# A change to a kernel

A Trainium2 kernel in raw Bass. Each change is traced through the code before it is run; then its result is given, and at the end why.

## The inputs

From the reference program:

~~~python
kernel_name = 'mk_gps_d1_gnn_r32_a1e355'
~~~

The reference program's inputs, by name, type and shape:

~~~text
x: float32 [3125, 256]
src: int32 [50000]
dst: int32 [50000]
edge_weight: float32 [50000]
L0_gnn_W: float32 [512, 256]
L0_gnn_b: float32 [256]
L0_mix_w_qkv: float32 [768, 256, 5]
L0_mix_bn_gamma: float32 [768]
L0_mix_bn_beta: float32 [768]
L0_mix_w_dw: float32 [768, 1, 5]
L0_mix_w_pw: float32 [768, 32, 1]
L0_mix_w_res: float32 [256, 512, 1]
L0_mix_b_res: float32 [256]
L0_ffn_Wr: float32 [256, 8]
L0_ffn_br: float32 [8]
L0_ffn_ln_g: float32 [8, 256]
L0_ffn_ln_b: float32 [8, 256]
L0_ffn_W1: float32 [8, 256, 1024]
L0_ffn_b1: float32 [8, 1024]
L0_ffn_W2: float32 [8, 1024, 256]
L0_ffn_b2: float32 [8, 256]
~~~

## The kernel

This version passes the check below. Parts that the changes do not touch are left out, as marked.

~~~python
from contextlib import ExitStack
import numpy as np
import concourse.bass as bass
from concourse import mybir
ALU = mybir.AluOpType
ACT = mybir.ActivationFunctionType
AX = mybir.AxisListType.X
F32 = mybir.dt.float32
BF16 = mybir.dt.bfloat16
I32 = mybir.dt.int32
ds = bass.ds
N, C, E = 3125, 256, 50000
T = 125
NT = N // T
EC = E // T
EB = 416
assert EB >= (E + NT * 127) // 128
Q3 = 768
OC = Q3 // 128
NG = 16
TC = 500
NE, H = 8, 1024
TB = (2 * N + NE * 127) // 128
ROUND = 12582912.0
CEIL = 127.0 / 128 - 0.5 + 1.0 / 256
FLOOR = -0.5 + 1.0 / 256
LN_EPS = 1e-5
MAXNORM = float(np.float32(1.0 - 1e-5))
REACH = float(np.arctanh(np.float64(MAXNORM)))
MIN_NORM = 1e-15
ATT_EPS = 1e-15
GR = 16
def need(eng, sem, count):
    if isinstance(count, int) and count <= 0:
        return
    eng.wait_ge(sem, count)
def over(eng, count, ring, body, ahead=0, peel=1):
    last = (count - ahead) // ring
    for t in range(min(peel * ring, count)):
        body(t, t % ring, t // ring)
    if last > peel:
        with eng.Fori(peel, last) as i:
            for s in range(ring):
                body(i * ring + s, s, i)
    for t in range(max(peel, last) * ring, count):
        body(t, t % ring, t // ring)
def build(nc, io):
    with ExitStack() as ctx:
        def sb(name, shape, dt=F32):
            return ctx.enter_context(nc.sbuf_tensor(name, shape, dt))
        def sem(name):
            return ctx.enter_context(nc.semaphore(name))
        A = sb("arena_a", [128, OC * N])
        CC = sb("arena_c", [128, 4 * N + GR * C])
        D = sb("arena_d", [128, 4 * H])
        ED = sb("arena_e", [128, 4 * H])
        X = sb("x", [128, NT, C])
        node = sb("node", [128, 4 * C])
# ... lines 59 to 62 left out
        HC = A[:, :].rearrange("p (j n) -> p j n", j=OC)
        W1 = A[:, 0:NE * 2 * H].rearrange("p (e k h) -> p e k h", e=NE, k=2)
        b2s = A[0:3, NE * 2 * H:NE * 2 * H + NE * C // 2].bitcast(BF16).rearrange("p (e c) -> p e c", e=NE)
        XNT = CC[:, 0:2 * N].rearrange("p (k n) -> p k n", k=2)
        S = CC[:, 2 * N:4 * N]
        HT = S.rearrange("p (k n) -> p k n", k=2)
        SUP = HT
        R = CC[:, 4 * N:]
        ring = R.rearrange("p (g c) -> p g c", g=GR)
        W2 = CC[:, 0:NE * 8 * C].rearrange("p (e k c) -> p e k c", e=NE, k=8)
        def cutter(area):
            at = [0]
            def cut(n, dt=F32):
                a = area[:, at[0]:at[0] + n]
                at[0] += n
                return a if dt == F32 else a.bitcast(dt)
            return cut
        cut = cutter(small)
        iota, ident, tri, ones = [cut(128) for _ in range(4)]
        pcol = cut(1)
# ... lines 83 to 88 left out
        gcol = cut(2)
        bcol = cut(2)
        b1T = cut(8 * NE).rearrange("p (j e) -> p j e", j=8)
        b1c = [cut(8) for _ in range(2)]
        ones3 = cut(64, BF16)
        (rstd, s1, nrm, sq_h, sq_s, cc_, epsc, o2, f2, tmpa, tmpb, tmpc, rstd2, wgt1,
         wgt2) = [cut(NT)[0:T, :] for _ in range(15)]
        stats = cut(NT * 6)[0:T, :].rearrange("p (t k) -> p t k", t=NT)
        mv = cut(NT * 2)[0:T, :].rearrange("p (t k) -> p t k", t=NT)
        mean_, var_ = mv[:, :, 0], mv[:, :, 1]
        cut = cutter(ED)
# ... lines 100 to 106 left out
        zero = S[:, 0:1792]
        cut = cutter(S[:, 1792:])
# ... lines 109 to 115 left out
        cut = cutter(D)
        wq = cut(2 * Q3).rearrange("p (k c) -> p k c", k=2)
        bd = cut(OC * 128).rearrange("p (j c) -> p j c", j=OC)
        wres = cut(4 * C).rearrange("p (k c) -> p k c", k=4)
        bres = cut(C)[0:T, :]
        cut = cutter(sb("bn", [128, 50 * OC]))
        dw, gamma, beta, bna, bnb, bnt = [cut(OC) for _ in range(6)]
        bst = cut(42 * OC).rearrange("p (j i k) -> p j i k", j=OC, i=7)
        bmv = cut(2 * OC).rearrange("p (j k) -> p j k", j=OC)
        cut = cutter(R)
# ... lines 126 to 129 left out
        cut = cutter(S)
# ... lines 131 to 135 left out
        cut = cutter(D)
        bhi, bmid, blo = [cut(C // 2, BF16)[0:NE, :] for _ in range(3)]
        gnnW = cut(4 * C).rearrange("p (k c) -> p k c", k=4)
        zT = [cut(2 * T).rearrange("p (k n) -> p k n", k=2) for _ in range(2)]
        sel = [cut(T) for _ in range(4)]
        cut = cutter(D)
        gel = [cut(H) for _ in range(2)]
        W1b = [a.rearrange("p (k h) -> p k h", k=2) for a in (D[:, 2 * H:4 * H], ED[:, 0:2 * H])]
        xsb = [node[:, C * s:C * s + C] for s in range(4)]
        xb = [a[0:T, :] for a in xsb]
        cut = cutter(R)
        gst = [cut(2 * T).rearrange("p (k n) -> p k n", k=2) for _ in range(4)]
        cut = cutter(A[:, NE * (2 * H + C // 2):])
        xeT = [cut(2 * 128).rearrange("p (k n) -> p k n", k=2) for _ in range(2)]
        ysb = [cut(C) for _ in range(2)]
        cut = cutter(ED)
        lg, oh1, oh2, cand, t1, t2 = [cut(200)[0:T, :].rearrange("p (t e) -> p t e", t=NT) for _ in range(6)]
        msum, tot, cs, pos = [cut(200)[0:T, :] for _ in range(4)]
        m1, m2, i1, i2, e21, den1 = [cut(NT)[0:T, :] for _ in range(6)]
        sl = cut(2 * NT)[0:T, :].rearrange("p (t c) -> p t c", t=NT)
        bexp, bend, adj8 = [cut(NE)[0:T, :] for _ in range(3)]
        bcmp = cut(TB * NE)[0:1, :].rearrange("p (b e) -> p b e", b=TB)
        brow = cut(TB)[0:1, :]
        slots = sb("slots", [128, NT, 2], I32)
        tix = sb("tix", [128, 4, 2], I32)
        expert_row = sb("expert_row", [128, TB], I32)
        ps = ctx.enter_context(nc.psum_tensor("ps", [128, 8, 512], F32))
        psf = ps[:, :, :].rearrange("p b n -> p (b n)")
        ld_edges, ld_x, ld_w, ld_bd = sem("ld_edges"), sem("ld_x"), sem("ld_w"), sem("ld_bd")
        zeroed = sem("zeroed")
        filled = sem("filled")
# ... lines 167 to 169 left out
        row_out = sem("row_out")
        act_go = sem("act_go")
        st_done, mix_added, m_gb = sem("stats_done"), sem("mixing_added"), sem("m_gb")
# ... lines 173 to 179 left out
        staged, go = sem("edge_staged"), sem("pool_go")
# ... lines 181 to 191 left out
        n_st, n_mm, n_v = sem("node_staged"), sem("node_mm"), sem("node_v")
        z_ready, z_tr, z_T, z_lg = sem("z_ready"), sem("z_tr"), sem("z_T"), sem("z_lg")
        routed, prefixed = sem("routed"), sem("prefixed")
        tok_slots = sem("token_slots_ready")
        t_st = sem("token_staged")
        ts = [sem(f"token_scattered{k}") for k in range(8)]
        w1_in, w2_in, b_in, b_split, b3_in = sem("w1_in"), sem("w2_in"), sem("b_in"), sem("b_split"), sem("b3_in")
        xs_in = [sem(f"xs_in{k}") for k in range(4)]
        m_xt, m_xe, m_g1, m_ge, m_g2, m_y = [sem("m_" + n) for n in ("xt", "xe", "g1", "ge", "g2", "y")]
        m_w1, dve_go = sem("m_w1"), sem("dve_go")
        ys_out = [sem(f"ys_stored{k}") for k in range(2)]
        ys_all = sem("ys_all")
        c_ix = sem("combine_index")
        cg = [sem(f"combine_gathered{k}") for k in range(8)]
        c_v = sem("combined")
        out_st = [sem(f"out_stored{k}") for k in range(4)]
        block = ctx.enter_context(nc.Block())
        @block.sync
        def _(sp):
# ... lines 211 to 227 left out
            for a in range(4):
                sp.dma_start(bd[32 * a:32 * a + 32, :, 32 * a:32 * a + 32],
                             io["w_pwT"].rearrange("k (j a c) -> k j a c", j=OC, a=4)[:, :, a, :]).then_inc(ld_bd, 16)
            sp.dma_start(io["rec_d"].rearrange("(p j) f -> p (j f)", p=128), zero[:, 0:EB * 4]).then_inc(filled, 16)
            per = TB * C // 8
            xs_fill = io["xs_d"].rearrange("(p j) f -> p (j f)", p=128)
            for k in range(8):
                sp.dma_start(xs_fill[:, k * per:(k + 1) * per], zero[:, 0:per]).then_inc(filled, 16)
            sp.wait_ge(etile_ready, 1)
            sp.dma_start(tile_row[0:1, :], etile_i).then_inc(tile_row_in, 16)
            xn_t = io["xn_d"].rearrange("(t p) c -> p t c", p=T)
            def store_xn(t, s, r):
                need(sp, xn_ready, t + 1)
                sp.dma_start(xn_t[:, ds(t, 1), :], xnb[s].unsqueeze(1)).then_inc(xn_store[s], 16)
            over(sp, NT, 2, store_xn)
            for k in range(16):
# ... lines 244 to 251 left out
            for i, part in enumerate((bhi, bmid, blo)):
                sp.dma_start(b2s[i:i + 1, :, :], part).then_inc(b3_in, 16)
            sp.wait_ge(n_mm, NT)
            for e in range(NE):
                sp.dma_start(W2[:, e, :, :], io["W2"][e].rearrange("(k p) c -> p k c", p=128)).then_inc(w2_in, 16)
            for k in range(8):
                sp.wait_ge(ts[k], 16 * len(range(k // 2, NT, 4)))
            xs_b = io["xs_d"].rearrange("(b p) c -> p b c", p=128)
            ys_b = io["ys_d"].rearrange("(b p) c -> p b c", p=128)
            for b in range(3):
                sp.dma_start(xsb[b], xs_b[:, b, :]).then_inc(xs_in[b], 16)
            def experts_io(b, s, r):
                if not isinstance(b, int) or b + 3 < TB:
                    need(sp, m_xt, b)
                    sp.dma_start(xsb[(s + 3) % 4].unsqueeze(1), xs_b[:, ds(b + 3, 1), :]).then_inc(xs_in[(s + 3) % 4], 16)
                need(sp, m_y, b + 1)
                sp.dma_start(ys_b[:, ds(b, 1), :], ysb[s % 2].unsqueeze(1)).then_inc(ys_out[s % 2], 16)
            over(sp, TB, 4, experts_io, ahead=3)
            for k in range(2):
                sp.wait_ge(ys_out[k], 16 * (TB // 2))
            sp.sem_inc(ys_all, 1)
            out_t = io["out"].rearrange("(t p) c -> p t c", p=T)
            def store_out(t, s, r):
                need(sp, c_v, 2 * (t + 1))
                sp.dma_start(out_t[:, ds(t, 1), :], xb[s].unsqueeze(1)).then_inc(out_st[s], 16)
            over(sp, NT, 4, store_out)
            for s in range(4):
                sp.wait_ge(out_st[s], 16 * len(range(s, NT, 4)))
        @block.gpsimd
        def _(pool):
            nc.gpsimd.iota(iota, [[1, 128]], base=0, channel_multiplier=0,
                           allow_small_or_imprecise_dtypes=True).then_inc(pool_c, 1)
            nc.gpsimd.iota(pcol, [[0, 1]], base=0, channel_multiplier=1,
                           allow_small_or_imprecise_dtypes=True).then_inc(pool_c, 1)
            nc.gpsimd.iota(jcol, [[1, 4]], base=0, channel_multiplier=4,
                           allow_small_or_imprecise_dtypes=True).then_inc(pool_c, 1)
            pool.wait_ge(slots_ready, 1)
            pool.wait_ge(rec_ready, 3)
            pool.wait_ge(filled, 16 * 9)
            def stage_edges(u, h, r):
                for k in range(8):
                    need(pool, sc[8 * h + k], r * 16)
                nc.gpsimd.tensor_copy(stage_i[0:T, h, :], slot_i[0:T, ds(u * 8, 8)]).then_inc(staged, 1)
                nc.gpsimd.tensor_copy(stage_r[0:T, h, :, :], rec[0:T, ds(u * 8, 8), :]).then_inc(staged, 1)
                need(pool, staged, 2 * (u + 1))
                pool.sem_inc(go, 1)
                for k in range(8):
                    pool.indirect_dma_start(io["rec_d"], bass.IndirectOffsetOnAxis(stage_i[0:T, h, k:k + 1], 0),
                                            stage_r[0:T, h, k, :], None).then_inc(sc[8 * h + k], 16)
            over(pool, EC // 8, 2, stage_edges)
            for k in range(2):
                pool.wait_ge(xn_store[k], 16 * len(range(k, NT, 2)))
            pool.wait_ge(recs_in, 16)
            pool.wait_ge(p2_ft, NT)
            def gather_edges(u, h, r):
                need(pool, g_mm, 8 * u - 8)
                nc.gpsimd.tensor_copy(gix[:, h, :], recs[:, ds(u * 8, 8), 0:1].rearrange("p j f -> p (j f)")).then_inc(gix_ready, 1)
                need(pool, gix_ready, u + 1)
                pool.sem_inc(go, 1)
                for k in range(8):
                    pool.indirect_dma_start(ring[:, 8 * h + k, :], None, io["xn_d"],
                                            bass.IndirectOffsetOnAxis(gix[:, h, k:k + 1], 0)).then_inc(gth[8 * h + k], 16)
            over(pool, EB // 8, 2, gather_edges)
            pool.wait_ge(tok_slots, 1)
            def scatter_tokens(t, s, r):
                need(pool, t_st, 2 * (t + 1))
                pool.sem_inc(go, 1)
                for c in range(2):
                    pool.indirect_dma_start(io["xs_d"], bass.IndirectOffsetOnAxis(tix[0:T, s, c:c + 1], 0),
                                            xb[s], None).then_inc(ts[2 * s + c], 16)
            over(pool, NT, 4, scatter_tokens)
            pool.wait_ge(ys_all, 1)
            def gather_tokens(t, s, r):
                need(pool, c_v, 2 * (t - 3))
                nc.gpsimd.tensor_copy(tix[0:T, s, :], slots[0:T, ds(t, 1), :].rearrange("p a b -> p (a b)")).then_inc(c_ix, 1)
                need(pool, c_ix, t + 1)
                pool.sem_inc(go, 1)
                for c in range(2):
                    pool.indirect_dma_start(gel[c][0:T, C * s:C * s + C], None, io["ys_d"],
                                            bass.IndirectOffsetOnAxis(tix[0:T, s, c:c + 1], 0)).then_inc(cg[2 * s + c], 16)
            over(pool, NT, 4, gather_tokens)
        @block.tensor
        def _(pe):
            pe.wait_ge(e_cnt, 1)
            nc.tensor.matmul(ps[0:T, 6, 0:NT], tri[0:T, 0:T], ecnt, start=True, stop=True)
            nc.tensor.matmul(ps[0:T, 7, 0:NT], ones[0:T, 0:T], ecnt, start=True, stop=True).then_inc(e_pre, 1)
            def transposes(t, s, r):
                need(pe, h_ready, t + 1)
# ... lines 340 to 366 left out
            def pass1(t, s, r):
                need(pe, p1_st, t + 1)
                need(pe, p1_sq, 2 * (t - 1))
                channels(s, hst[s]).then_inc(p1_mm, 1)
# ... lines 371 to 415 left out
            def logits(t, s):
                need(pe, z_T, t + 1)
                for k in range(2):
                    mm = nc.tensor.matmul(ps[0:T, 7, ds(t * NE, NE)], zT[s][:, k, :], Wr[:, k, :], start=(k == 0), stop=(k == 1))
                mm.then_inc(z_lg, 1)
            def token_transposes(t, s, r):
                need(pe, z_ready, t + 1)
                need(pe, z_T, t - 1)
                for k in range(2):
                    mm = nc.tensor.transpose(ps[:, s, 128 * k:128 * k + T], xb[s][:, 128 * k:128 * k + 128], ident[0:T, 0:T])
                mm.then_inc(z_tr, 1)
                if not isinstance(t, int) or t >= 1:
                    logits(t - 1, 1 - s)
            over(pe, NT, 2, token_transposes)
            logits(NT - 1, (NT - 1) % 2)
            pe.wait_ge(routed, 1)
            nc.tensor.matmul(ps[0:T, 0, 0:200], tri[0:T, 0:T], msum, start=True, stop=True)
            nc.tensor.matmul(ps[0:T, 1, 0:200], ones[0:T, 0:T], msum, start=True, stop=True).then_inc(prefixed, 1)
            pe.wait_ge(w1_in, 16 * NE)
            pe.wait_ge(w2_in, 16 * NE)
            pe.wait_ge(b3_in, 48)
            pe.wait_ge(tok_slots, 1)
            def ex_x(b, s, r):
                pe.wait_ge(xs_in[s], 16 * (r + 1))
                need(pe, m_xe, 2 * b)
                for k in range(2):
# ... lines 442 to 461 left out
            def expert_of(b):
                return pe.value_load(expert_row[0:1, ds(b, 1)], min_val=0, max_val=NE - 1)
# ... lines 464 to 473 left out
        def _(act):
            act.wait_ge(row_in, 1)
            nc.scalar.activation(nrm, tmpa, ACT.Sqrt).then_inc(row_out, 1)
            act.wait_ge(row_in, 2)
            nc.scalar.activation(tmpb, tmpa, ACT.Sqrt).then_inc(row_out, 1)
            act.wait_ge(row_in, 3)
            nc.scalar.activation(tmpc, tmpa, ACT.Ln).then_inc(row_out, 1)
            act.wait_ge(filled, 16 * 9)
            act.wait_ge(rec_ready, 3)
            act.wait_ge(tile_row_in, 16)
            def tp_out(t, s, r):
                need(act, tp_done, t + 1)
                act.sem_inc(act_go, 1)
                nc.scalar.activation(XNT[:, :, ds(t * T, T)], ps[:, s, 0:256].rearrange("p (k n) -> p k n", k=2)[:, :, 0:T],
                                     ACT.Copy).then_inc(tp_evac, 1)
                nc.scalar.activation(HT[:, :, ds(t * T, T)], ps[:, s, 256:512].rearrange("p (k n) -> p k n", k=2)[:, :, 0:T],
                                     ACT.Copy).then_inc(tp_evac, 1)
            over(act, NT, 2, tp_out)
            def project_out(i, n):
                for j in range(OC):
                    need(act, qk_mm, OC * i + j + 1)
                    act.sem_inc(act_go, 1)
                    nc.scalar.activation(HC[:, j, ds(i * TC, n)], ps[:, j, 0:n], ACT.Copy).then_inc(qk_act, 1)
# ... lines 497 to 527 left out
            def mix_store(t, s):
                need(act, p2_ft, t + 1)
                act.sem_inc(act_go, 1)
                nc.scalar.activation(HC[0:T, 0:4, ds(t * T, C // 4)], ps[0:T, 6 + s, 0:C].rearrange("p (q c) -> p q c", q=4), ACT.Copy).then_inc(p2_out, 1)
# ... lines 532 to 562 left out
            act.wait_ge(row_in, 7)
            nc.scalar.activation(tmpb, tmpa, ACT.Sqrt).then_inc(row_out, 1)
            act.wait_ge(row_in, 8)
            nc.scalar.activation(tmpb, tmpa, ACT.Sqrt).then_inc(row_out, 1)
            def z_copy(t, s, r):
                need(act, z_tr, t + 1)
                need(act, z_lg, t - 1)
                act.sem_inc(act_go, 1)
                nc.scalar.activation(zT[s], ps[:, s, 0:256].rearrange("p (k n) -> p k n", k=2)[:, :, 0:T], ACT.Copy).then_inc(z_T, 1)
            over(act, NT, 2, z_copy)
            act.wait_ge(row_in, 9)
            nc.scalar.activation(e21, e21, ACT.Exp).then_inc(row_out, 1)
            def gelu(b, s, r):
                need(act, m_g1, b + 1)
                need(act, m_gb, 3 * (b + 1))
                need(act, m_g2, b - 1)
                for j in range(8):
                    ins = nc.scalar.activation(gel[s][:, 128 * j:128 * j + 128],
                                               psf[:, 1024 * s + 128 * j:1024 * s + 128 * j + 128], ACT.Gelu,
                                               bias=b1c[s][:, j:j + 1])
                ins.then_inc(m_ge, 1)
                if not isinstance(b, int) or b >= 1:
                    y_copy(b - 1, 1 - s, r + s - 1)
            def y_copy(b, s, r):
                need(act, m_g2, b + 1)
                need(act, ys_out[s], 16 * r)
                nc.scalar.activation(ysb[s], ps[:, 4 + s, 0:C], ACT.Copy).then_inc(m_y, 1)
            over(act, TB, 2, gelu, peel=2)
            y_copy(TB - 1, (TB - 1) % 2, (TB - 1) // 2)
        @block.vector
        def _(v):
            V = nc.vector
            count = [0]
            def chain(ins):
                count[0] += 1
                ins.then_inc(dve_step, 1)
                v.wait_ge(dve_step, count[0])
            V.memset(zero, 0.0).then_inc(zeroed, 1)
# ... lines 601 to 649 left out
            def layer_stats(t, s, r):
                V.bn_stats(stats[:, ds(t, 1), :].rearrange("p a k -> p (a k)"),
                           X[0:T, ds(t, 1), :].rearrange("p a c -> p (a c)")).then_inc(st_done, 1)
            def layer_aggr():
                for t in range(NT):
                    last = V.bn_aggr(mv[:, t, :], stats[:, t, :])
                return last
# ... lines 657 to 691 left out
            def project_stats(i, n):
                for j in range(OC):
                    need(v, qk_act, OC * i + j + 1)
                    V.bn_stats(bst[:, j, ds(i, 1), :].rearrange("p a k -> p (a k)"), HC[:, j, ds(i * TC, n)]).then_inc(qk_dve, 1)
# ... lines 696 to 715 left out
            def stage1(t, s, r):
                need(v, p1_mm, t - 1)
                V.tensor_copy(hst[s], HC[:, :, ds(t * T, T)]).then_inc(p1_st, 1)
# ... lines 719 to 729 left out
            chain(V.tensor_tensor(cc_, tmpa, tmpb, ALU.mult))
            chain(V.reciprocal(epsc, cc_))
            chain(V.tensor_scalar(epsc, epsc, ATT_EPS, None, ALU.mult))
            v.wait_ge(filled, 16 * 9)
            def stage2(t, s):
                need(v, p2_mm, t - 1)
                V.tensor_copy(hst[s], HC[:, :, ds(t * T, T)]).then_inc(p2_st, 1)
# ... lines 737 to 767 left out
            def project_bias(t, s, r):
                f = HC[0:T, 0:4, ds(t * T, C // 4)]
                V.scalar_tensor_tensor(f, f, cc_[:, ds(t, 1)], bres4, ALU.mult, ALU.add).then_inc(ft_ready, 1)
# ... lines 771 to 780 left out
            def add_mixing(t, s, r):
                xt = X4[:, ds(t, 1), :, :].rearrange("p a q c -> p (a q) c")
                V.scalar_tensor_tensor(xt, HC[0:T, 0:4, ds(t * T, C // 4)], tmpb[:, ds(t, 1)], xt,
                                       ALU.mult, ALU.add).then_inc(mix_added, 1)
# ... lines 785 to 795 left out
            def select(b, s):
                need(v, g_mm, b - 3)
                V.tensor_scalar(sel[s], iota[:, 0:T], recs[:, ds(b, 1), 1:2].rearrange("p a f -> p (a f)"),
                                recs[:, ds(b, 1), 2:3].rearrange("p a f -> p (a f)"), ALU.is_equal, ALU.mult).then_inc(selm, 1)
# ... lines 800 to 815 left out
            def stage_nodes(t, s):
                need(v, n_mm, t - 1)
                V.tensor_copy(gst[s], XNT[:, :, ds(t * T, T)]).then_inc(n_st, 1)
                V.tensor_copy(gst[2 + s], SUP[:, :, ds(t * T, T)]).then_inc(n_st, 1)
# ... lines 820 to 833 left out
            V.tensor_scalar(tmpa, var_, LN_EPS, None, ALU.add).then_inc(row_in, 1)
            v.wait_ge(row_out, 9)
            chain(V.reciprocal(rstd, tmpb))
            chain(V.tensor_tensor(tmpa, var_, rstd, ALU.mult))
            chain(V.tensor_tensor(tmpa, tmpa, rstd, ALU.mult))
            V.tensor_scalar(tmpa, tmpa, LN_EPS, None, ALU.add).then_inc(row_in, 1)
            v.wait_ge(row_out, 10)
            chain(V.reciprocal(rstd2, tmpb))
            chain(V.tensor_tensor(rstd2, rstd2, rstd, ALU.mult))
            def normalise2(t, s, r):
                need(v, z_tr, t - 1)
                V.tensor_scalar(xb[s], X[0:T, ds(t, 1), :].rearrange("p a c -> p (a c)"), mean_[:, ds(t, 1)],
                                rstd[:, ds(t, 1)], ALU.subtract, ALU.mult).then_inc(z_ready, 1)
            over(v, NT, 2, normalise2)
            v.wait_ge(z_lg, NT)
            chain(V.tensor_tensor(lg, ps[0:T, 7, 0:NT * NE].rearrange("p (t e) -> p t e", t=NT),
                                  br[0:T, :].unsqueeze(1).to_broadcast([T, NT, NE]), ALU.add))
# ... lines 851 to 880 left out
            chain(V.tensor_tensor(t2, cand, oh2, ALU.mult))
            V.tensor_reduce(sl[:, :, 0], t1, AX, ALU.add)
            chain(V.tensor_reduce(sl[:, :, 1], t2, AX, ALU.add))
            chain(V.tensor_copy(slots[0:T, :, :], sl))
            chain(V.tensor_tensor(bcmp, iota[0:1, 0:TB].unsqueeze(2).to_broadcast([1, TB, NE]),
                                  bend[0:1, :].unsqueeze(1).to_broadcast([1, TB, NE]), ALU.is_ge))
            chain(V.tensor_reduce(brow, bcmp, AX, ALU.add))
            chain(V.tensor_scalar(expert_row[0:1, :], brow, NE - 1.0, None, ALU.min))
            v.wait_ge(row_out, 11)
            chain(V.tensor_scalar(den1, e21, 1.0, None, ALU.add))
            chain(V.reciprocal(wgt1, den1))
            chain(V.tensor_tensor(wgt2, wgt1, e21, ALU.mult))
            v.sem_inc(tok_slots, 1)
            def stage_tokens(t, s, r):
                for c in range(2):
                    need(v, ts[2 * s + c], 16 * r)
                V.tensor_copy(tix[0:T, s, :], slots[0:T, ds(t, 1), :].rearrange("p a b -> p (a b)")).then_inc(t_st, 1)
                V.tensor_scalar(xb[s], X[0:T, ds(t, 1), :].rearrange("p a c -> p (a c)"), mean_[:, ds(t, 1)],
                                rstd2[:, ds(t, 1)], ALU.subtract, ALU.mult).then_inc(t_st, 1)
            over(v, NT, 4, stage_tokens)
            def expert_in(b, s):
                e = v.value_load(expert_row[0:1, ds(b, 1)], min_val=0, max_val=NE - 1)
                need(v, m_g1, b - 1)
                need(v, m_ge, b - 1)
                need(v, m_xe, 2 * b)
                v.sem_inc(dve_go, 1)
                V.tensor_copy(W1b[s], W1[:, ds(e, 1), :, :].rearrange("p e k h -> p (e k) h")).then_inc(m_w1, 1)
                V.tensor_copy(gcol, lng[:, :, ds(e, 1)].rearrange("p k e -> p (k e)")).then_inc(m_gb, 1)
                V.tensor_copy(bcol, lnb[:, :, ds(e, 1)].rearrange("p k e -> p (k e)")).then_inc(m_gb, 1)
                V.tensor_copy(b1c[s], b1T[:, :, ds(e, 1)].rearrange("p k e -> p (k e)")).then_inc(m_gb, 1)
                need(v, m_xt, b + 1)
                need(v, m_gb, 3 * (b + 1))
                for k in range(2):
                    V.tensor_scalar(xeT[s][:, k, :], ps[:, 6, 128 * k:128 * k + 128], gcol[:, k:k + 1],
                                    bcol[:, k:k + 1], ALU.mult, ALU.add).then_inc(m_xe, 1)
            v.wait_ge(w1_in, 16 * NE)
            expert_in(0, 0)
            def expert_v(b, s, r):
                if not isinstance(b, int) or b + 1 < TB:
                    expert_in(b + 1, 1 - s)
            over(v, TB, 2, expert_v, ahead=1)
            def combine(t, s, r):
                v.wait_ge(cg[2 * s], 16 * (r + 1))
                need(v, out_st[s], 16 * r)
                V.scalar_tensor_tensor(xb[s], gel[0][0:T, C * s:C * s + C], wgt1[:, ds(t, 1)],
                                       X[0:T, ds(t, 1), :].rearrange("p a c -> p (a c)"), ALU.mult, ALU.add).then_inc(c_v, 1)
                v.wait_ge(cg[2 * s + 1], 16 * (r + 1))
                need(v, c_v, 2 * t + 1)
                V.scalar_tensor_tensor(xb[s], gel[1][0:T, C * s:C * s + C], wgt2[:, ds(t, 1)], xb[s],
                                       ALU.mult, ALU.add).then_inc(c_v, 1)
            over(v, NT, 4, combine)
INPUTS = ["x", "src", "dst", "edge_weight", "gnn_W", "gnn_b", "w_qT", "bn_gamma", "bn_beta", "w_dw", "w_pwT",
          "w_resT", "b_res", "Wr", "br", "ln_gT", "ln_bT", "W1", "b1T", "W2", "b2"]
def kernel(x, src, dst, edge_weight, L0_gnn_W, L0_gnn_b, L0_mix_w_qkv, L0_mix_bn_gamma, L0_mix_bn_beta,
           L0_mix_w_dw, L0_mix_w_pw, L0_mix_w_res, L0_mix_b_res, L0_ffn_Wr, L0_ffn_br, L0_ffn_ln_g,
           L0_ffn_ln_b, L0_ffn_W1, L0_ffn_b1, L0_ffn_W2, L0_ffn_b2):
    import concourse.bacc as bacc
    from concourse.bass_utils import run_bass_kernel_spmd
    def by_chunk(a):
        return np.asarray(a).reshape(OC, 128).T
    values = [x, src, dst, edge_weight, L0_gnn_W, L0_gnn_b, np.asarray(L0_mix_w_qkv)[:, :, 2].T,
              by_chunk(L0_mix_bn_gamma), by_chunk(L0_mix_bn_beta), by_chunk(np.asarray(L0_mix_w_dw)[:, 0, 2]), np.asarray(L0_mix_w_pw)[:, :, 0].T,
              np.asarray(L0_mix_w_res)[:, :, 0].T, L0_mix_b_res, L0_ffn_Wr, L0_ffn_br,
              np.asarray(L0_ffn_ln_g).T, np.asarray(L0_ffn_ln_b).T, L0_ffn_W1,
              np.asarray(L0_ffn_b1).reshape(NE, 8, 128).transpose(2, 1, 0), L0_ffn_W2, L0_ffn_b2]
    nc = bacc.Bacc("TRN2", target_bir_lowering=False, num_devices=1)
    arrays, io = {}, {}
    for name, value in zip(INPUTS, values):
        a = np.ascontiguousarray(value)
        arrays["in_" + name] = a
        io[name] = nc.dram_tensor("in_" + name, a.shape, mybir.dt.from_np(a.dtype), kind="ExternalInput").ap()
    io["out"] = nc.dram_tensor("out", (N, C), F32, kind="ExternalOutput").ap()
    io["xn_d"] = nc.dram_tensor("xn_d", (N, C), F32, kind="Internal").ap()
    io["rec_d"] = nc.dram_tensor("rec_d", (EB * 128, 4), F32, kind="Internal").ap()
    io["xs_d"] = nc.dram_tensor("xs_d", (TB * 128, C), F32, kind="Internal").ap()
    io["ys_d"] = nc.dram_tensor("ys_d", (TB * 128, C), F32, kind="Internal").ap()
    build(nc, io)
    return run_bass_kernel_spmd(nc, [arrays], core_ids=[0]).results[0]["out"]
~~~

## The check

Each version is built for the chip and then run in the instruction-level simulator with its race detector on. The run must end, and the outputs must be finite and agree with the reference within bounds. A version can fail by a data race, a semaphore race, a deadlock, NaN or inf, wrong values, a read of memory that it has not written, or a refusal by the build. The simulator fills memory that was never written with NaN and refuses most reads of bytes that still belong to an earlier tile.

## Change 1, to the kernel above

~~~diff
--- before.py
+++ after.py
@@ -21,6 +21,8 @@
 TC = 500
 NE, H = 8, 1024
 TB = (2 * N + NE * 127) // 128
+ZW = C + NE
+LC = 5
 ROUND = 12582912.0
 CEIL = 127.0 / 128 - 0.5 + 1.0 / 256
 FLOOR = -0.5 + 1.0 / 256
@@ -91,7 +93,7 @@
         b1T = cut(8 * NE).rearrange("p (j e) -> p j e", j=8)
         b1c = [cut(8) for _ in range(2)]
         ones3 = cut(64, BF16)
-        (rstd, s1, nrm, sq_h, sq_s, cc_, epsc, o2, f2, tmpa, tmpb, tmpc, rstd2, wgt1,
+        (rstd, s1, nrm, sq_h, sq_s, cc_, epsc, o2, f2, tmpa, tmpb, tmpc, rz, wgt1,
          wgt2) = [cut(NT)[0:T, :] for _ in range(15)]
         stats = cut(NT * 6)[0:T, :].rearrange("p (t k) -> p t k", t=NT)
         mv = cut(NT * 2)[0:T, :].rearrange("p (t k) -> p t k", t=NT)
@@ -118,7 +120,8 @@
         bd = cut(OC * 128).rearrange("p (j c) -> p j c", j=OC)
         wres = cut(4 * C).rearrange("p (k c) -> p k c", k=4)
         bres = cut(C)[0:T, :]
-        cut = cutter(sb("bn", [128, 50 * OC]))
+        bn = sb("bn", [128, 50 * OC])
+        cut = cutter(bn)
         dw, gamma, beta, bna, bnb, bnt = [cut(OC) for _ in range(6)]
         bst = cut(42 * OC).rearrange("p (j i k) -> p j i k", j=OC, i=7)
         bmv = cut(2 * OC).rearrange("p (j k) -> p j k", j=OC)
@@ -139,10 +142,13 @@
         zT = [cut(2 * T).rearrange("p (k n) -> p k n", k=2) for _ in range(2)]
         sel = [cut(T) for _ in range(4)]
         cut = cutter(D)
+        lists = [cut(2 * LC * 64, BF16)[0:T, :].rearrange("p (i n) -> p i n", i=2 * LC) for _ in range(2)]
+        owner = [cut(3 * LC * TB, BF16)[0:T, :].rearrange("p (i f b) -> p i f b", i=2 * LC, f=3) for _ in range(2)]
+        cut = cutter(D)
         gel = [cut(H) for _ in range(2)]
         W1b = [a.rearrange("p (k h) -> p k h", k=2) for a in (D[:, 2 * H:4 * H], ED[:, 0:2 * H])]
-        xsb = [node[:, C * s:C * s + C] for s in range(4)]
-        xb = [a[0:T, :] for a in xsb]
+        xb = [node[0:T, C * s:C * s + C] for s in range(4)]
+        xsb = [ED[:, 3040 + ZW * s:3040 + ZW * s + ZW] for s in range(4)]
         cut = cutter(R)
         gst = [cut(2 * T).rearrange("p (k n) -> p k n", k=2) for _ in range(4)]
         cut = cutter(A[:, NE * (2 * H + C // 2):])
@@ -156,9 +162,16 @@
         bexp, bend, adj8 = [cut(NE)[0:T, :] for _ in range(3)]
         bcmp = cut(TB * NE)[0:1, :].rearrange("p (b e) -> p b e", b=TB)
         brow = cut(TB)[0:1, :]
-        slots = sb("slots", [128, NT, 2], I32)
-        tix = sb("tix", [128, 4, 2], I32)
-        expert_row = sb("expert_row", [128, TB], I32)
+        slot_b = sl.rearrange("p t c -> p (t c)")
+        slot_p, slot_q = [cut(2 * NT)[0:T, :] for _ in range(2)]
+        assert NE * 2 * H + NE * C // 2 + 2 * 256 + 2 * C <= OC * N
+        cut = cutter(bn)
+        fetch, home = [cut(TB, I32) for _ in range(2)]
+        lcol, ocol = [cut(TB) for _ in range(2)]
+        gates = sb("gates", [128, NE * NT])[0:T, :].rearrange("p (t e) -> p t e", t=NT)
+        wcol = cut(4)
+        pone, ppad = [cut(1) for _ in range(2)]
+        expert_row = CC[:, NE * 8 * C:NE * 8 * C + TB].bitcast(I32)
         ps = ctx.enter_context(nc.psum_tensor("ps", [128, 8, 512], F32))
         psf = ps[:, :, :].rearrange("p b n -> p (b n)")
         ld_edges, ld_x, ld_w, ld_bd = sem("ld_edges"), sem("ld_x"), sem("ld_w"), sem("ld_bd")
@@ -193,18 +206,15 @@
         z_ready, z_tr, z_T, z_lg = sem("z_ready"), sem("z_tr"), sem("z_T"), sem("z_lg")
         routed, prefixed = sem("routed"), sem("prefixed")
         tok_slots = sem("token_slots_ready")
-        t_st = sem("token_staged")
-        ts = [sem(f"token_scattered{k}") for k in range(8)]
+        z_put, z_out, g_ready, g_out = sem("z_scaled"), sem("z_stored"), sem("gates_ready"), sem("gates_stored")
+        base_out = sem("out_base_stored")
+        l_hot, l_own, l_tile, l_mm, l_idx = sem("list_hot"), sem("list_owner"), sem("list_tile"), sem("list_mm"), sem("list_indices")
         w1_in, w2_in, b_in, b_split, b3_in = sem("w1_in"), sem("w2_in"), sem("b_in"), sem("b_split"), sem("b3_in")
         xs_in = [sem(f"xs_in{k}") for k in range(4)]
         m_xt, m_xe, m_g1, m_ge, m_g2, m_y = [sem("m_" + n) for n in ("xt", "xe", "g1", "ge", "g2", "y")]
         m_w1, dve_go = sem("m_w1"), sem("dve_go")
-        ys_out = [sem(f"ys_stored{k}") for k in range(2)]
-        ys_all = sem("ys_all")
-        c_ix = sem("combine_index")
-        cg = [sem(f"combine_gathered{k}") for k in range(8)]
-        c_v = sem("combined")
-        out_st = [sem(f"out_stored{k}") for k in range(4)]
+        m_wc = sem("m_wc")
+        added = sem("expert_added")
         block = ctx.enter_context(nc.Block())
         @block.sync
         def _(sp):
@@ -229,10 +239,6 @@
                 sp.dma_start(bd[32 * a:32 * a + 32, :, 32 * a:32 * a + 32],
                              io["w_pwT"].rearrange("k (j a c) -> k j a c", j=OC, a=4)[:, :, a, :]).then_inc(ld_bd, 16)
             sp.dma_start(io["rec_d"].rearrange("(p j) f -> p (j f)", p=128), zero[:, 0:EB * 4]).then_inc(filled, 16)
-            per = TB * C // 8
-            xs_fill = io["xs_d"].rearrange("(p j) f -> p (j f)", p=128)
-            for k in range(8):
-                sp.dma_start(xs_fill[:, k * per:(k + 1) * per], zero[:, 0:per]).then_inc(filled, 16)
             sp.wait_ge(etile_ready, 1)
             sp.dma_start(tile_row[0:1, :], etile_i).then_inc(tile_row_in, 16)
             xn_t = io["xn_d"].rearrange("(t p) c -> p t c", p=T)
@@ -254,29 +260,16 @@
             sp.wait_ge(n_mm, NT)
             for e in range(NE):
                 sp.dma_start(W2[:, e, :, :], io["W2"][e].rearrange("(k p) c -> p k c", p=128)).then_inc(w2_in, 16)
-            for k in range(8):
-                sp.wait_ge(ts[k], 16 * len(range(k // 2, NT, 4)))
-            xs_b = io["xs_d"].rearrange("(b p) c -> p b c", p=128)
-            ys_b = io["ys_d"].rearrange("(b p) c -> p b c", p=128)
-            for b in range(3):
-                sp.dma_start(xsb[b], xs_b[:, b, :]).then_inc(xs_in[b], 16)
-            def experts_io(b, s, r):
-                if not isinstance(b, int) or b + 3 < TB:
-                    need(sp, m_xt, b)
-                    sp.dma_start(xsb[(s + 3) % 4].unsqueeze(1), xs_b[:, ds(b + 3, 1), :]).then_inc(xs_in[(s + 3) % 4], 16)
-                need(sp, m_y, b + 1)
-                sp.dma_start(ys_b[:, ds(b, 1), :], ysb[s % 2].unsqueeze(1)).then_inc(ys_out[s % 2], 16)
-            over(sp, TB, 4, experts_io, ahead=3)
-            for k in range(2):
-                sp.wait_ge(ys_out[k], 16 * (TB // 2))
-            sp.sem_inc(ys_all, 1)
-            out_t = io["out"].rearrange("(t p) c -> p t c", p=T)
-            def store_out(t, s, r):
-                need(sp, c_v, 2 * (t + 1))
-                sp.dma_start(out_t[:, ds(t, 1), :], xb[s].unsqueeze(1)).then_inc(out_st[s], 16)
-            over(sp, NT, 4, store_out)
-            for s in range(4):
-                sp.wait_ge(out_st[s], 16 * len(range(s, NT, 4)))
+            out_t = io["out"][0:N, :].rearrange("(t p) c -> p t c", p=T)
+            for t in range(0, NT, 5):
+                sp.wait_ge(n_v, 4 * (t + 5))
+                sp.dma_start(out_t[:, t:t + 5, :], X[0:T, t:t + 5, :]).then_inc(base_out, 16)
+            z_t = io["z_d"].rearrange("(t p) c -> p t c", p=T)
+            for t in range(0, NT, 5):
+                sp.wait_ge(z_put, t + 5)
+                sp.dma_start(z_t[:, t:t + 5, 0:C], X[0:T, t:t + 5, :]).then_inc(z_out, 16)
+            sp.wait_ge(g_ready, 1)
+            sp.dma_start(z_t[:, :, C:ZW], gates).then_inc(g_out, 16)
         @block.gpsimd
         def _(pool):
             nc.gpsimd.iota(iota, [[1, 128]], base=0, channel_multiplier=0,
@@ -287,7 +280,7 @@
                            allow_small_or_imprecise_dtypes=True).then_inc(pool_c, 1)
             pool.wait_ge(slots_ready, 1)
             pool.wait_ge(rec_ready, 3)
-            pool.wait_ge(filled, 16 * 9)
+            pool.wait_ge(filled, 16)
             def stage_edges(u, h, r):
                 for k in range(8):
                     need(pool, sc[8 * h + k], r * 16)
@@ -312,24 +305,25 @@
                     pool.indirect_dma_start(ring[:, 8 * h + k, :], None, io["xn_d"],
                                             bass.IndirectOffsetOnAxis(gix[:, h, k:k + 1], 0)).then_inc(gth[8 * h + k], 16)
             over(pool, EB // 8, 2, gather_edges)
-            pool.wait_ge(tok_slots, 1)
-            def scatter_tokens(t, s, r):
-                need(pool, t_st, 2 * (t + 1))
-                pool.sem_inc(go, 1)
-                for c in range(2):
-                    pool.indirect_dma_start(io["xs_d"], bass.IndirectOffsetOnAxis(tix[0:T, s, c:c + 1], 0),
-                                            xb[s], None).then_inc(ts[2 * s + c], 16)
-            over(pool, NT, 4, scatter_tokens)
-            pool.wait_ge(ys_all, 1)
-            def gather_tokens(t, s, r):
-                need(pool, c_v, 2 * (t - 3))
-                nc.gpsimd.tensor_copy(tix[0:T, s, :], slots[0:T, ds(t, 1), :].rearrange("p a b -> p (a b)")).then_inc(c_ix, 1)
-                need(pool, c_ix, t + 1)
-                pool.sem_inc(go, 1)
-                for c in range(2):
-                    pool.indirect_dma_start(gel[c][0:T, C * s:C * s + C], None, io["ys_d"],
-                                            bass.IndirectOffsetOnAxis(tix[0:T, s, c:c + 1], 0)).then_inc(cg[2 * s + c], 16)
-            over(pool, NT, 4, gather_tokens)
+            pool.wait_ge(l_idx, 1)
+            pool.wait_ge(z_out, 16 * (NT // 5))
+            pool.wait_ge(g_out, 16)
+            def fetch_tokens(b):
+                need(pool, m_xt, b - 3)
+                need(pool, m_wc, b - 3)
+                pool.indirect_dma_start(xsb[b % 4], None, io["z_d"],
+                                        bass.IndirectOffsetOnAxis(fetch[:, b:b + 1], 0)).then_inc(xs_in[b % 4], 16)
+            for b in range(3):
+                fetch_tokens(b)
+            pool.wait_ge(base_out, 16 * (NT // 5))
+            for b in range(TB):
+                if b + 3 < TB:
+                    fetch_tokens(b + 3)
+                pool.wait_ge(m_y, b + 1)
+                need(pool, added, 16 * b)
+                pool.indirect_dma_start(io["out"], bass.IndirectOffsetOnAxis(home[:, b:b + 1], 0), ysb[b % 2], None,
+                                        compute_op=ALU.add, oob_is_err=True).then_inc(added, 16)
+            pool.wait_ge(added, 16 * TB)
         @block.tensor
         def _(pe):
             pe.wait_ge(e_cnt, 1)
@@ -422,15 +416,24 @@
                 need(pe, z_ready, t + 1)
                 need(pe, z_T, t - 1)
                 for k in range(2):
-                    mm = nc.tensor.transpose(ps[:, s, 128 * k:128 * k + T], xb[s][:, 128 * k:128 * k + 128], ident[0:T, 0:T])
+                    mm = nc.tensor.transpose(ps[:, s % 2, 128 * k:128 * k + T], xb[s][:, 128 * k:128 * k + 128], ident[0:T, 0:T])
                 mm.then_inc(z_tr, 1)
                 if not isinstance(t, int) or t >= 1:
-                    logits(t - 1, 1 - s)
-            over(pe, NT, 2, token_transposes)
+                    logits(t - 1, 1 - s % 2)
+            over(pe, NT, 4, token_transposes)
             logits(NT - 1, (NT - 1) % 2)
             pe.wait_ge(routed, 1)
             nc.tensor.matmul(ps[0:T, 0, 0:200], tri[0:T, 0:T], msum, start=True, stop=True)
             nc.tensor.matmul(ps[0:T, 1, 0:200], ones[0:T, 0:T], msum, start=True, stop=True).then_inc(prefixed, 1)
+            for g in range(NT // LC):
+                pe.wait_ge(l_hot, g + 1)
+                pe.wait_ge(l_own, g + 1)
+                pe.wait_ge(l_tile, g + 1)
+                for i in range(2 * LC):
+                    mm = nc.tensor.matmul(ps[:, 2, 0:2 * TB], lists[g % 2][:, i, :],
+                                          owner[g % 2][:, i, 1:3, :].rearrange("p f b -> p (f b)"),
+                                          start=(g == 0 and i == 0), stop=(g == NT // LC - 1 and i == 2 * LC - 1))
+                mm.then_inc(l_mm, 1)
             pe.wait_ge(w1_in, 16 * NE)
             pe.wait_ge(w2_in, 16 * NE)
             pe.wait_ge(b3_in, 48)
@@ -478,7 +481,7 @@
             nc.scalar.activation(tmpb, tmpa, ACT.Sqrt).then_inc(row_out, 1)
             act.wait_ge(row_in, 3)
             nc.scalar.activation(tmpc, tmpa, ACT.Ln).then_inc(row_out, 1)
-            act.wait_ge(filled, 16 * 9)
+            act.wait_ge(filled, 16)
             act.wait_ge(rec_ready, 3)
             act.wait_ge(tile_row_in, 16)
             def tp_out(t, s, r):
@@ -568,27 +571,34 @@
                 need(act, z_tr, t + 1)
                 need(act, z_lg, t - 1)
                 act.sem_inc(act_go, 1)
-                nc.scalar.activation(zT[s], ps[:, s, 0:256].rearrange("p (k n) -> p k n", k=2)[:, :, 0:T], ACT.Copy).then_inc(z_T, 1)
-            over(act, NT, 2, z_copy)
+                nc.scalar.activation(zT[s % 2], ps[:, s % 2, 0:256].rearrange("p (k n) -> p k n", k=2)[:, :, 0:T], ACT.Copy).then_inc(z_T, 1)
+                nc.scalar.activation(X[0:T, ds(t, 1), :].rearrange("p a c -> p (a c)"), xb[s], ACT.Copy,
+                                     scale=rz[:, ds(t, 1)]).then_inc(z_put, 1)
+            act.wait_ge(base_out, 16 * (NT // 5))
+            over(act, NT, 4, z_copy)
             act.wait_ge(row_in, 9)
             nc.scalar.activation(e21, e21, ACT.Exp).then_inc(row_out, 1)
+            for g in range(NT // LC):
+                act.wait_ge(l_hot, g + 1)
+                nc.scalar.activation(owner[g % 2][:, :, 1, :], owner[g % 2][:, :, 0, :], ACT.Copy, scale=pone[0:T, :]).then_inc(l_own, 1)
             def gelu(b, s, r):
                 need(act, m_g1, b + 1)
                 need(act, m_gb, 3 * (b + 1))
                 need(act, m_g2, b - 1)
                 for j in range(8):
-                    ins = nc.scalar.activation(gel[s][:, 128 * j:128 * j + 128],
-                                               psf[:, 1024 * s + 128 * j:1024 * s + 128 * j + 128], ACT.Gelu,
-                                               bias=b1c[s][:, j:j + 1])
+                    ins = nc.scalar.activation(gel[s % 2][:, 128 * j:128 * j + 128],
+                                               psf[:, 1024 * (s % 2) + 128 * j:1024 * (s % 2) + 128 * j + 128], ACT.Gelu,
+                                               bias=b1c[s % 2][:, j:j + 1])
                 ins.then_inc(m_ge, 1)
                 if not isinstance(b, int) or b >= 1:
-                    y_copy(b - 1, 1 - s, r + s - 1)
-            def y_copy(b, s, r):
+                    y_copy(b - 1, (s + 3) % 4)
+            def y_copy(b, s):
                 need(act, m_g2, b + 1)
-                need(act, ys_out[s], 16 * r)
-                nc.scalar.activation(ysb[s], ps[:, 4 + s, 0:C], ACT.Copy).then_inc(m_y, 1)
-            over(act, TB, 2, gelu, peel=2)
-            y_copy(TB - 1, (TB - 1) % 2, (TB - 1) // 2)
+                need(act, m_wc, b + 1)
+                need(act, added, 16 * (b - 1))
+                nc.scalar.activation(ysb[s % 2], ps[:, 4 + s % 2, 0:C], ACT.Copy, scale=wcol[:, s:s + 1]).then_inc(m_y, 1)
+            over(act, TB, 4, gelu)
+            y_copy(TB - 1, (TB - 1) % 4)
         @block.vector
         def _(v):
             V = nc.vector
@@ -730,7 +740,7 @@
             chain(V.tensor_tensor(cc_, tmpa, tmpb, ALU.mult))
             chain(V.reciprocal(epsc, cc_))
             chain(V.tensor_scalar(epsc, epsc, ATT_EPS, None, ALU.mult))
-            v.wait_ge(filled, 16 * 9)
+            v.wait_ge(filled, 16)
             def stage2(t, s):
                 need(v, p2_mm, t - 1)
                 V.tensor_copy(hst[s], HC[:, :, ds(t * T, T)]).then_inc(p2_st, 1)
@@ -838,13 +848,13 @@
             chain(V.tensor_tensor(tmpa, tmpa, rstd, ALU.mult))
             V.tensor_scalar(tmpa, tmpa, LN_EPS, None, ALU.add).then_inc(row_in, 1)
             v.wait_ge(row_out, 10)
-            chain(V.reciprocal(rstd2, tmpb))
-            chain(V.tensor_tensor(rstd2, rstd2, rstd, ALU.mult))
+            chain(V.reciprocal(rz, tmpb))
             def normalise2(t, s, r):
-                need(v, z_tr, t - 1)
+                need(v, z_tr, t - 3)
+                need(v, z_put, t - 3)
                 V.tensor_scalar(xb[s], X[0:T, ds(t, 1), :].rearrange("p a c -> p (a c)"), mean_[:, ds(t, 1)],
                                 rstd[:, ds(t, 1)], ALU.subtract, ALU.mult).then_inc(z_ready, 1)
-            over(v, NT, 2, normalise2)
+            over(v, NT, 4, normalise2)
             v.wait_ge(z_lg, NT)
             chain(V.tensor_tensor(lg, ps[0:T, 7, 0:NT * NE].rearrange("p (t e) -> p t e", t=NT),
                                   br[0:T, :].unsqueeze(1).to_broadcast([T, NT, NE]), ALU.add))
@@ -881,54 +891,71 @@
             chain(V.tensor_tensor(t2, cand, oh2, ALU.mult))
             V.tensor_reduce(sl[:, :, 0], t1, AX, ALU.add)
             chain(V.tensor_reduce(sl[:, :, 1], t2, AX, ALU.add))
-            chain(V.tensor_copy(slots[0:T, :, :], sl))
+            chain(V.tensor_scalar(slot_q, slot_b, 1.0 / 128, FLOOR, ALU.mult, ALU.add))
+            chain(V.tensor_scalar(slot_q, slot_q, ROUND, -ROUND, ALU.add, ALU.add))
+            chain(V.scalar_tensor_tensor(slot_p, slot_q, -128.0, slot_b, ALU.mult, ALU.add))
+            v.wait_ge(row_out, 11)
+            chain(V.tensor_scalar(den1, e21, 1.0, None, ALU.add))
+            chain(V.reciprocal(wgt1, den1))
+            chain(V.tensor_tensor(wgt2, wgt1, e21, ALU.mult))
+            V.tensor_tensor(t1, oh1, wgt1.unsqueeze(2).to_broadcast([T, NT, NE]), ALU.mult)
+            chain(V.tensor_tensor(t2, oh2, wgt2.unsqueeze(2).to_broadcast([T, NT, NE]), ALU.mult))
+            V.tensor_tensor(gates, t1, t2, ALU.add).then_inc(g_ready, 1)
+            V.tensor_scalar(pone, pcol, 1.0, None, ALU.add)
+            V.tensor_scalar(ppad, pcol, float(N + 1), None, ALU.add)
+            def slot_lists(g):
+                n, o = 2 * LC, 2 * LC * g
+                need(v, l_mm, g - 1)
+                V.tensor_tensor(lists[g % 2], slot_p[:, o:o + n].unsqueeze(2).to_broadcast([T, n, 128]),
+                                iota[0:T, :].unsqueeze(1).to_broadcast([T, n, 128]), ALU.is_equal)
+                own = owner[g % 2][:, :, 0, :]
+                V.tensor_tensor(own, slot_q[:, o:o + n].unsqueeze(2).to_broadcast([T, n, TB]),
+                                iota[0:T, 0:TB].unsqueeze(1).to_broadcast([T, n, TB]), ALU.is_equal).then_inc(l_hot, 1)
+            def slot_tiles(g):
+                v.wait_ge(l_hot, g + 1)
+                V.tensor_tensor(owner[g % 2][:, :, 2, :].rearrange("p (t c) b -> p t c b", c=2),
+                                owner[g % 2][:, :, 0, :].rearrange("p (t c) b -> p t c b", c=2),
+                                iota[0:T, LC * g:LC * g + LC].unsqueeze(2).unsqueeze(3).to_broadcast([T, LC, 2, TB]),
+                                ALU.mult).then_inc(l_tile, 1)
+            v.wait_ge(b3_in, 48)
+            for g in range(NT // LC):
+                slot_lists(g)
+                slot_tiles(g)
             chain(V.tensor_tensor(bcmp, iota[0:1, 0:TB].unsqueeze(2).to_broadcast([1, TB, NE]),
                                   bend[0:1, :].unsqueeze(1).to_broadcast([1, TB, NE]), ALU.is_ge))
             chain(V.tensor_reduce(brow, bcmp, AX, ALU.add))
             chain(V.tensor_scalar(expert_row[0:1, :], brow, NE - 1.0, None, ALU.min))
-            v.wait_ge(row_out, 11)
-            chain(V.tensor_scalar(den1, e21, 1.0, None, ALU.add))
-            chain(V.reciprocal(wgt1, den1))
-            chain(V.tensor_tensor(wgt2, wgt1, e21, ALU.mult))
             v.sem_inc(tok_slots, 1)
-            def stage_tokens(t, s, r):
-                for c in range(2):
-                    need(v, ts[2 * s + c], 16 * r)
-                V.tensor_copy(tix[0:T, s, :], slots[0:T, ds(t, 1), :].rearrange("p a b -> p (a b)")).then_inc(t_st, 1)
-                V.tensor_scalar(xb[s], X[0:T, ds(t, 1), :].rearrange("p a c -> p (a c)"), mean_[:, ds(t, 1)],
-                                rstd2[:, ds(t, 1)], ALU.subtract, ALU.mult).then_inc(t_st, 1)
-            over(v, NT, 4, stage_tokens)
+            v.wait_ge(l_mm, NT // LC)
+            chain(V.tensor_copy(ocol, ps[:, 2, 0:TB]))
+            chain(V.scalar_tensor_tensor(lcol, ps[:, 2, TB:2 * TB], float(T), ocol, ALU.mult, ALU.add))
+            chain(V.tensor_scalar(ocol, ocol, 0.0, ppad, ALU.is_equal, ALU.mult))
+            V.tensor_scalar(fetch, lcol, -1.0, 0.0, ALU.add, ALU.max)
+            V.scalar_tensor_tensor(home, lcol, -1.0, ocol, ALU.add, ALU.add).then_inc(l_idx, 1)
             def expert_in(b, s):
+                h = s % 2
                 e = v.value_load(expert_row[0:1, ds(b, 1)], min_val=0, max_val=NE - 1)
                 need(v, m_g1, b - 1)
                 need(v, m_ge, b - 1)
                 need(v, m_xe, 2 * b)
                 v.sem_inc(dve_go, 1)
-                V.tensor_copy(W1b[s], W1[:, ds(e, 1), :, :].rearrange("p e k h -> p (e k) h")).then_inc(m_w1, 1)
+                V.tensor_copy(W1b[h], W1[:, ds(e, 1), :, :].rearrange("p e k h -> p (e k) h")).then_inc(m_w1, 1)
                 V.tensor_copy(gcol, lng[:, :, ds(e, 1)].rearrange("p k e -> p (k e)")).then_inc(m_gb, 1)
                 V.tensor_copy(bcol, lnb[:, :, ds(e, 1)].rearrange("p k e -> p (k e)")).then_inc(m_gb, 1)
-                V.tensor_copy(b1c[s], b1T[:, :, ds(e, 1)].rearrange("p k e -> p (k e)")).then_inc(m_gb, 1)
+                V.tensor_copy(b1c[h], b1T[:, :, ds(e, 1)].rearrange("p k e -> p (k e)")).then_inc(m_gb, 1)
                 need(v, m_xt, b + 1)
                 need(v, m_gb, 3 * (b + 1))
                 for k in range(2):
-                    V.tensor_scalar(xeT[s][:, k, :], ps[:, 6, 128 * k:128 * k + 128], gcol[:, k:k + 1],
+                    V.tensor_scalar(xeT[h][:, k, :], ps[:, 6, 128 * k:128 * k + 128], gcol[:, k:k + 1],
                                     bcol[:, k:k + 1], ALU.mult, ALU.add).then_inc(m_xe, 1)
+                need(v, m_y, b - 3)
+                V.tensor_copy(wcol[:, s:s + 1], xsb[s][:, C:ZW][:, ds(e, 1)]).then_inc(m_wc, 1)
             v.wait_ge(w1_in, 16 * NE)
             expert_in(0, 0)
             def expert_v(b, s, r):
                 if not isinstance(b, int) or b + 1 < TB:
-                    expert_in(b + 1, 1 - s)
-            over(v, TB, 2, expert_v, ahead=1)
-            def combine(t, s, r):
-                v.wait_ge(cg[2 * s], 16 * (r + 1))
-                need(v, out_st[s], 16 * r)
-                V.scalar_tensor_tensor(xb[s], gel[0][0:T, C * s:C * s + C], wgt1[:, ds(t, 1)],
-                                       X[0:T, ds(t, 1), :].rearrange("p a c -> p (a c)"), ALU.mult, ALU.add).then_inc(c_v, 1)
-                v.wait_ge(cg[2 * s + 1], 16 * (r + 1))
-                need(v, c_v, 2 * t + 1)
-                V.scalar_tensor_tensor(xb[s], gel[1][0:T, C * s:C * s + C], wgt2[:, ds(t, 1)], xb[s],
-                                       ALU.mult, ALU.add).then_inc(c_v, 1)
-            over(v, NT, 4, combine)
+                    expert_in(b + 1, (s + 1) % 4)
+            over(v, TB, 4, expert_v, ahead=1)
 INPUTS = ["x", "src", "dst", "edge_weight", "gnn_W", "gnn_b", "w_qT", "bn_gamma", "bn_beta", "w_dw", "w_pwT",
           "w_resT", "b_res", "Wr", "br", "ln_gT", "ln_bT", "W1", "b1T", "W2", "b2"]
 def kernel(x, src, dst, edge_weight, L0_gnn_W, L0_gnn_b, L0_mix_w_qkv, L0_mix_bn_gamma, L0_mix_bn_beta,
@@ -949,10 +976,9 @@
         a = np.ascontiguousarray(value)
         arrays["in_" + name] = a
         io[name] = nc.dram_tensor("in_" + name, a.shape, mybir.dt.from_np(a.dtype), kind="ExternalInput").ap()
-    io["out"] = nc.dram_tensor("out", (N, C), F32, kind="ExternalOutput").ap()
+    io["out"] = nc.dram_tensor("out", (N + 128, C), F32, kind="ExternalOutput").ap()
     io["xn_d"] = nc.dram_tensor("xn_d", (N, C), F32, kind="Internal").ap()
     io["rec_d"] = nc.dram_tensor("rec_d", (EB * 128, 4), F32, kind="Internal").ap()
-    io["xs_d"] = nc.dram_tensor("xs_d", (TB * 128, C), F32, kind="Internal").ap()
-    io["ys_d"] = nc.dram_tensor("ys_d", (TB * 128, C), F32, kind="Internal").ap()
+    io["z_d"] = nc.dram_tensor("z_d", (N, ZW), F32, kind="Internal").ap()
     build(nc, io)
-    return run_bass_kernel_spmd(nc, [arrays], core_ids=[0]).results[0]["out"]
+    return run_bass_kernel_spmd(nc, [arrays], core_ids=[0]).results[0]["out"][0:N]
~~~

### Trace

1. The diff in order:
 - Constants `ZW`=264 and `LC`=5. `rstd2` becomes `rz`.
 - `bn` is named. `lists`/`owner` are cut from D. `xb` stays on `node`, and `xsb` moves to ED at 3040.
 - `slot_p`/`slot_q` join ED. `fetch`, `home`, `lcol`, `ocol`, `wcol`, `pone`, `ppad` are cut from `bn`. `gates` is new, and `expert_row` moves into CC.
 - Semaphores for scatter and combine go. `z_put`, `z_out`, `g_ready`, `g_out`, `base_out`, `l_*`, `m_wc`, `added` come.
 - SP loses the `xs_d` fill (`filled` 16*9 to 16) and the expert I/O. It stores X to `out`, then scaled z and gates to `z_d`.
 - Pool gathers from `z_d` and add-scatters into `out`.
 - PE goes to ring 4 in the transposes and adds list matmuls in bank 2. ACT writes z back into X, builds `owner` plane 1, and scales y by `wcol`.
 - DVE builds the lists, `fetch`, `home`, `wcol`. `combine` is gone. `out` has N+128 rows, sliced on return.

2. Sizes. TB = (6250+1016)//128 = 56. ED routing: 1200+800+150+50+24+448+56 = 2728, plus 100 gives 2828, under 3040. `xsb` ends at 3040+4*264 = 4096, exactly 4*H. `lists` take 2*640 and `owner` 2*840 floats: 2960 of 4096. The `bn` cuts total 224+4+2 = 230 of 300. `expert_row` is CC 16384 to 16440, and CC has 12500+4096 = 16596. SBUF grows by 800 bytes for `gates` and loses 456. The full total needs allocations that are left out, such as the size of `small`, so it cannot be formed.

3. Do `lists`/`owner` trample live D? They overlie `bhi`, `bmid`, `blo`, `gnnW`, `zT`, `sel`. The DMAs reading the bias parts are covered by `v.wait_ge(b3_in, 48)`. The last `zT` read is covered by `v.wait_ge(z_lg, NT)`. `gnnW` belongs to the node phase and `sel` to the edge sums, whose PE lines are left out; DVE's later statistics depend on their results. At the other end, `W1b[0]` (D 2048 on) is written in `expert_in(0)` after `v.wait_ge(l_mm, NT // LC)`, and `gel` only after expert matmuls. Closed by those waits.

4. List loop by hand. g=0: DVE writes `lists[0]` and plane 0, with `l_hot`=1 on the second write. ACT writes plane 1 after `l_hot`, DVE plane 2 after the same wait. PE waits for all three, then issues ten matmuls, `start` only at g=0, i=0. g=2 reuses buffer 0 after `need(v, l_mm, 1)`, meaning PE finished g=0, having itself waited for ACT's plane. g=4 ends at `l_mm`=5. Operands are bf16 on both sides, the moving size is 112, and the output is one bank. Values are p+1 ≤ 125 and t ≤ 24, exact in bf16, with fp32 accumulation. The `slot_tiles` pattern has three free dimensions, which fits the three 3-D patterns the Trainium skill gives for this instruction.

5. Does bank 2 collide? DVE reads `ps[:, 2, ...]` after `l_mm` 5. Expert matmuls may use banks 2 and 3, but PE first needs `xs_in`, which needs Pool's `l_idx`, incremented after both reads. The second PSUM read has only one PSUM tensor input. No overlap.

6. Index values. A filled slot gives `ocol`=p+1 and `lcol`=125t+p+1, so `fetch` and `home` are the token. An empty slot gives 0: `fetch`=max(-1,0)=0, `home`=-1+p+3126=3125+p, at most 3252, inside N+128. Within a tile one expert is served, so a token appears once and dump rows differ by p. The Trainium skill's warning on repeated indices in one scatter is met.

7. z path. t=0..3 fill four `xb` slots. t=4 waits `z_tr` 1 and `z_put` 1, so slot 0 has been read by PE and ACT. t=24 has s=0, bank 0, and logits index 1-0 = 1 for t=23. ACT overwrites X[t] after `z_tr` t+1, which follows DVE's read of X[t], and after `base_out` 80, so the residual is already stored. `rz` is chained before `z_ready`, which reaches ACT through PE. Scaling normalised z by `rz` equals the old `rstd*rstd2` product.

8. Semaphores with several DMAs in flight: `base_out` and `z_out` are waited on only at their full 80, `g_out` at 16. For `xs_in[k]`, fetch b+4 waits `m_xt` b+1, hence after PE consumed that count. `added` has one DMA in flight, since scatter b waits 16*b. ACT's wait of 16*(b-1) before reusing `ysb` therefore names scatter b-2. This also meets the skill's accumulate warning: base stores and earlier adds have landed.

9. Expert cycle. b=0: gather, `m_xt`, `xeT`, `wcol[0]`; gelu(0). y_copy(0) runs in gelu(1), needing `m_wc` 1. `expert_in(4)` waits `m_y` 1, so `wcol[0]` was consumed. Fetch b+3 waits `m_xt` b and `m_wc` b, both earlier than y(b). Middle, b=20: `expert_in(21)` waits `m_y` 18, made in gelu(18), which needs nothing later. Last: y_copy(55) uses slot 3, and Pool ends at `added` 16*56. No cycle in the printed lines; the interior of the PE experts is left out.

10. Does removing the `xs_d` fill expose unwritten rows? Every fetch reads a real `z_d` row, written in full: columns 0:256 by `z_out`, 256:264 by `g_out`. But the add-scatter reads its destination, and rows 3125 to 3252 of `out` have no printed initial write. There are 7168-6250 = 918 padding slots, so those rows are certainly accumulated into. If `out` starts as NaN, the dump rows hold NaN. They are never read into SBUF, and `[0:N]` removes them from the result. Whether such an add is itself refused depends on how the run initialises an output tensor and whether it polices it. This remains open.

11. Routing weights: `oh1`/`oh2` are still one-hot, `gates` takes w1 and w2 at their experts, and `wcol` picks column e. `wgt1` follows `row_out` 11, produced by ACT before its list loop. y times the gate added to the stored X equals the old combine.

12. Weighing: buffers, counts and values close. The riskiest new access is the add-scatter into `out`. For real rows it closes on `pool.wait_ge(base_out, 16 * (NT // 5))` and `need(pool, added, 16 * b)`. For the dump rows, the final slice keeps their content out of the result, with some risk that the unwritten base is reported as NaN. The forecast is a pass with that reservation.

Verdict before the run: it passes the check (chance of passing: 60 in 100).

### Result

The version passed the check. It also gave the right result on a Trainium2 chip.

## Why change 1 passed

A near version failed with a data race:

~~~text
RaceCondition: Single-core race (core 0)
WRITE(arena_d) without proper synchronization with prior op READ(arena_d) that updates b3_in to 16, but this WRITE only waited on b3_in >= 0. The prior op is SDMA packets on HWDGE queue of SP (qSPDynamicHW) engines 0,1,2,3,4,5,6,7 (#58 on engine 0).
Prior Instruction I-136 :  SP DMACopy wait:S[b_split]>=1 out=[dt.bfloat16@arena_a_set+32768:[[37500, 1], [256, 8], [1, 256]]] in=[dt.bfloat16@arena_d_set:[[8192, 8], [1, 1], [1, 256]]] queue=qSPDynamicHW mode=Copy oob_is_err=True cce_op=AluOpType.bypass single_packet=False ant_dge_precooked=False  update:S[b3_in]+=16
[cut]
~~~

From that version to this one:

~~~diff
--- before.py
+++ after.py
@@ -918,4 +918,5 @@
                                 iota[0:T, LC * g:LC * g + LC].unsqueeze(2).unsqueeze(3).to_broadcast([T, LC, 2, TB]),
                                 ALU.mult).then_inc(l_tile, 1)
+            v.wait_ge(b3_in, 48)
             for g in range(NT // LC):
                 slot_lists(g)
~~~

The tightest place is the reuse of arena `D`. The change cuts `lists` and `owner` from column 0 of `D`, where `bhi`, `bmid` and `blo` lie: 3 × 128 = 384 columns, all inside `lists[0]`, which takes 640. SP copies those three into `b2s`, each copy adding 16 to `b3_in`. DVE's first `slot_lists(0)` writes `lists[0]`, with no wait of its own there: `need(v, l_mm, g - 1)` is empty for g=0.

`v.wait_ge(b3_in, 48)` closes this, since 48 is all three copies in full. The near version lacks only that line. Its message says a WRITE of `arena_d` waited only on `b3_in >= 0`, so nothing orders it after the read by I-136, a `qSPDynamicHW` copy from `arena_d` into `arena_a`. The writer's instruction is not named in what is printed; it is likely the `lists[0]` write of `slot_lists(0)`.

The rule is the message's, and the DMA page of the Trainium skill agrees: only the full completion count shows a transfer is done.

In the kernel before the change, the printed overwriter of those columns is `gel`. ACT writes it after `m_g1`, behind PE's `pe.wait_ge(b3_in, 48)`. PE still has that wait, but it comes after the list matmuls, too late for `lists`. This version also gave the right result on a chip; the near one on a chip is not run.

The trace in hindsight. The forecast was right. Step 3 decided it: it named the bias parts under `lists` and closed them with `v.wait_ge(b3_in, 48)`, the very line the near version lacks. Step 10 left open whether an add-scatter into rows 3125 to 3252 of `out`, which no printed line writes first, would be refused; the pass settles that for this check, and `[0:N]` drops those rows. Step 3 on `gnnW` and `sel`, and step 9 on PE's expert body, rested partly on left-out lines. Step 2 could not form the total space; the build's acceptance settles it.

To carry over. When a change lays new buffers over an arena, list the outstanding DMAs that read the old contents, and check that the new first writer comes behind a wait for their full completion count, on its own engine or, as `gel` behind PE's wait, on another engine whose later increment it waits for; a wait that another engine makes later does not cover it.
